# A change to a kernel

A Trainium2 kernel in raw Bass. Each change is traced through the code before it is run; then its result is given, and at the end why.

## The inputs

The reference program's inputs, by name, type and shape:

~~~text
x: float32 [8, 100, 512]
ctx_1024: float32 [8, 722, 512]
mask_BxS2_bk0: bool [8, 722]
L0_ffn_gate: float32 [512, 16]
L0_ffn_W1: float32 [16, 512, 1024]
L0_ffn_b1: float32 [16, 1024]
L0_ffn_W2: float32 [16, 1024, 512]
L0_ffn_b2: float32 [16, 512]
L1_xattn_ln_x_g: float32 [512]
L1_xattn_ln_x_b: float32 [512]
L1_xattn_ln_l_g: float32 [512]
L1_xattn_ln_l_b: float32 [512]
L1_xattn_q_gamma: float32 [64]
L1_xattn_k_gamma: float32 [64]
L1_xattn_W_q: float32 [512, 512]
L1_xattn_W_kv: float32 [512, 1024]
L1_xattn_W_out: float32 [512, 512]
L1_xattn_b_out: float32 [512]
L1_ffn_Wg: float32 [4, 512]
L1_ffn_bg: float32 [4]
L1_ffn_Wi: float32 [2048, 512]
L1_ffn_Wo: float32 [512, 2048]
L1_ffn_A: float32 [4, 4, 512]
L1_ffn_B: float32 [4, 2048, 4]
~~~

## The kernel

This version passes the check below. Parts that the changes do not touch are left out, as marked.

~~~python
import numpy as np
import concourse.bass as bass
from concourse import mybir
from contextlib import ExitStack
FP32 = mybir.dt.float32
BF16 = mybir.dt.bfloat16
I32 = mybir.dt.int32
U32 = mybir.dt.uint32
ALU = mybir.AluOpType
ACT = mybir.ActivationFunctionType
AX = mybir.AxisListType.X
B, S, D = 8, 100, 512
C = 722
P = 128
KD = D // P
# ... lines 16 to 21 left out
NB = P // B
BL = -(-C // NB)
SK = 1
ST = S + SK * (NB - 1)
PAD = ST - S
CP = NB * BL
E_N, H = 16, 1024
HJ = H // P
# ... lines 30 to 39 stand in the diff
    used = []
    def clear():
        nc.clear_and_free_semaphores(used)
        nc.all_engine_barrier()
    ctx.callback(clear)
    def sb(name, shape, dt=FP32):
        return ctx.enter_context(nc.sbuf_tensor(name, shape, dt))
    def pb(name, shape):
# ... lines 48 to 50 left out
        bank = ctx.enter_context(nc.psum_tensor(name, [P, 512], FP32))[0:shape[0], 0:n]
        return bank if len(shape) == 2 else bank.rearrange("p (a b) -> p a b", b=shape[2])
    def sem(name):
        used.append(nc.alloc_semaphore(name))
        return used[-1]
    return sb, pb, sem
def make_linker(eng, sem):
    def link(ins):
        sem[1] += 1
        ins.then_inc(sem[0], 1)
        eng.wait_ge(sem[0], sem[1])
# ... lines 62 to 65 left out
def distances(nc, io, res):
    ctx = ExitStack()
    with ctx:
        sb, pb, sem = allocator(nc, ctx)
        x_sb, ident = res["x"], res["ident"]
        ones = res["ones"]
# ... lines 72 to 85 left out
        ds = sb("ds", [P, 2, CT, ST])
# ... lines 87 to 89 left out
        pa = [pb(f"pa{i}", [P, CT]) for i in range(2)]
# ... lines 91 to 94 left out
        tp_ok, xt_ok, lens_ok, bb_mm, bb_ok = sem("tp_ok"), sem("xt_ok"), sem("lens_ok"), sem("bb_mm"), sem("bb_ok")
# ... lines 96 to 108 left out
        m0, m_in, lower0, tri_ok, kept_ok, rk_ok = (sem(n) for n in ("m0", "m_in", "lower0", "tri_ok", "kept_ok", "rk_ok"))
# ... lines 110 to 127 left out
        def store(act, b):
            act.wait_ge(ds_ok, b + 1)
            act.dma_start(res["dist"][b, 0:WHOLE * CT, :].rearrange("(p t) j -> p t j", t=CT),
                         ds[0:WHOLE, b % 2, :, :]).then_inc(ds_out[b % 2], 16)
            act.dma_start(res["dist"][b:b + 1, WHOLE * CT:C, :], ds[WHOLE:WHOLE + 1, b % 2, 0:MORE, :]).then_inc(ds_out[b % 2], 16)
# ... lines 133 to 157 left out
        def _(pool):
# ... lines 159 to 163 left out
            pool.affine_select(out=ident[:, :], in_=ident[:, :], compare_op=ALU.not_equal, fill=1.0, base=0,
                               pattern=[[-1, P]], channel_multiplier=1).then_inc(id1, 1)
# ... lines 166 to 168 left out
            pool.affine_select(out=lower[:, :], in_=lower[:, :], compare_op=ALU.is_gt, fill=0.0, base=0,
                               pattern=[[1, P]], channel_multiplier=-1).then_inc(tri_ok, 1)
# ... lines 171 to 176 left out
            for b in range(B):
                pool.affine_select(out=res["edge"][:, 0:1], in_=res["edge"][:, 0:1], compare_op=ALU.not_equal, fill=0.0, base=-NB * b,
                                   pattern=[[0, 1]], channel_multiplier=1).then_inc(edge_set, 1)
                pool.affine_select(out=res["edge"][:, b + 1:b + 2], in_=res["edge"][:, b + 1:b + 2], compare_op=ALU.not_equal, fill=1.0,
                                   base=-(NB * b + NB - 1), pattern=[[0, 1]], channel_multiplier=1).then_inc(edge_set, 1)
# ... lines 182 to 279 left out
        def _(pe):
            pe.wait_ge(id1, 1)
            pe.wait_ge(on, 1)
            def turn(b):
                pe.wait_ge(xl_ok, b + 1)
                if b >= 2:
                    pe.wait_ge(xt_ok, b - 1)
                for k in range(KD):
                    ins = pe.transpose(tp[b % 2][:, k, 0:S], xl[:, b, k * P:(k + 1) * P], ident[0:S, 0:S])
                ins.then_inc(tp_ok, 1)
# ... lines 290 to 341 left out
def warp(nc, io, res):
    ctx = ExitStack()
    with ctx:
        sb, pb, sem = allocator(nc, ctx)
        ctx_rows, fill, ident = res["ctx_rows"], res["fill"], res["ident"]
# ... lines 347 to 351 left out
        NC, NO = 2 * BL + 1, 2 * BL + 2
        code = res["reach_mem"][:, 0:ST * NC // 2 + 1].bitcast(BF16)[:, 0:ST * NC].rearrange("p (s c) -> p s c", c=NC)
# ... lines 354 to 369 left out
        idxf, t128, base = sb("idxf", [P, B]), sb("t128", [P, B]), sb("base_k", [P, B])
# ... lines 371 to 494 left out
        def gather(pool):
            for b in range(B):
                pool.indirect_dma_start(out=kept[:, b, :], out_offset=None, in_=io["ctx"].rearrange("b c d -> (b c) d"),
                                        in_offset=bass.IndirectOffsetOnAxis(ap=res["idx_k"][:, b:b + 1], axis=0)).then_inc(g_in[b], 16)
# ... lines 499 to 522 left out
        def turn_rows(pe, n):
            pe.wait_ge(unit_ok, n + 1)
            if n:
                pe.wait_ge(ln_ok, n)
            for k in range(KD):
                ins = pe.transpose(turned_x[:, k * P:(k + 1) * P], kept[:, n, k * P:(k + 1) * P], ident[:, :])
            ins.then_inc(t1_mm, 1)
        def keep_rows_T(act, n):
# ... lines 531 to 533 left out
            for k in range(KD):
                ins = act.activation(lnT[n % 2][:, k, :], turned_x[:, k * P:(k + 1) * P], ACT.Identity,
                                     scale=vec_w[:, 0, k:k + 1], bias=vec_w[:, 1, k:k + 1])
            ins.then_inc(ln_ok, 1)
        def products(pe, n, parts):
# ... lines 539 to 546 left out
            for i in parts:
                bank, c, k = (kbank, vbank)[i // KD][u], i // KD * D, i % KD
# ... lines 549 to 646 left out
        def _(sp):
            def rows(b):
# ... lines 649 to 785 left out
        ins = dve.bn_stats(stats[:, i, :], src[:, i, :])
    link(ins)
    for i in range(n):
        ins = dve.bn_aggr(mv[:, i, :], stats[:, i, :])
    link(ins)
def route(nc, io, res):
    ctx = ExitStack()
    with ctx:
        sb, pb, sem = allocator(nc, ctx)
        x_sb, ctx_rows, ident, ones = res["x"], res["ctx_rows"], res["ident"], res["ones"]
        NPF = 2
        pathb = res["pathb"]
        pathf = res["cost_mem"][:, B * D:B * D + NPF * CT * S].rearrange("p (t s) -> p t s", s=S)
        gate_w = sb("gate_w", [P, KD, E_N])
        xn = res["cost_mem"][0:S, 0:B * D].rearrange("p (b d) -> p b d", d=D)
# ... lines 801 to 807 stand in the diff
        top, topi = sb("top", [S, B, 8]), sb("topi", [S, B, 8], U32)
        iota_e = sb("iota_e", [S, E_N])
        hot = sb("hot", [S, TOPK, B, E_N], BF16)
        chosen, upto, fresh = (sb(n, [S, E_N, B], BF16) for n in ("chosen", "upto", "fresh"))
# ... lines 812 to 819 stand in the diff
        in_tile = res["reach_mem"][0:S, 0:KB * P // 2].bitcast(BF16).rearrange("p (i j) -> p i j", j=P)
        spare = ctx_rows[0:S, :, :].rearrange("p t d -> p (t d)")[:, 0:3 * KB * NT].bitcast(BF16)
        same = spare[:, 0:KB * NT].rearrange("p (i t) -> p i t", t=NT)
        of_tile = spare[:, KB * NT:3 * KB * NT].rearrange("p (i c t) -> p i c t", c=2, t=NT)
# ... lines 824 to 829 stand in the diff
        ptab = pb("ptab", [P, 2 * NT])
        same_ok, row_ok, in_ok, gate_ok, tab_mm, gate_mm, idx_ok, kept_rows, pl_rd = (sem(n) for n in (
            "same_ok", "row_ok", "in_ok", "gate_ok", "tab_mm", "gate_mm", "idx_ok", "kept_rows", "pl_rd"))
        px_whole = [pb(f"px{i}", [P, D]) for i in range(2)]
        px = [whole[0:S, :] for whole in px_whole]
        pt = [pb(f"pt{i}", [P, KD, P]) for i in range(2)]
        pl = [pb(f"pl{i}", [S, E_N]) for i in range(2)]
        prank = pb("prank", [S, E_N, B])
        ptot = pt[0][0:S, 0, 0:E_N]
# ... lines 839 to 847 left out
        def _(sp):
# ... lines 849 to 855 left out
            sp.dma_start(res["W_first"], io["W1"][0].rearrange("(k p) h -> p k h", p=P)).then_inc(res["w1_in"][0], 16)
            sp.dma_start(res["W_second"], io["W2"][0].rearrange("(j p) d -> p j d", p=P)).then_inc(res["w2_in"][0], 16)
            for b in range(B):
                sp.wait_ge(xn_ok, b + 1)
                sp.dma_start(res["sum_d"][b * S:(b + 1) * S, :], x_sb[:, b, :]).then_inc(kept_rows, 16)
                sp.dma_start(res["xn_d"][b * S:(b + 1) * S, :], xn[:, b, :]).then_inc(kept_rows, 16)
            sp.wait_ge(kept_rows, 32 * B)
        @block.gpsimd
        def _(pool):
            pool.iota(iota_e[:, :], pattern=[[1, E_N]], base=0, channel_multiplier=0,
                      allow_small_or_imprecise_dtypes=True).then_inc(cs_ok, 1)
            pool.memset(before[:, :], 0.0).then_inc(cs0, 1)
            pool.memset(fresh[:, :, :], 1.0).then_inc(cs0, 1)
            pool.wait_ge(cs0, 2)
            pool.memset(fresh[:, :, 0:1], 0.0).then_inc(cs_ok, 1)
# ... lines 871 to 891 stand in the diff
            def along_path(b):
                pe.wait_ge(res["rows_in"][b], 32)
# ... lines 894 to 902 left out
            def turn(b):
                pe.wait_ge(xn_ok, b + 1)
                if b >= 2:
                    pe.wait_ge(xnT_ok, b - 1)
                for k in range(KD):
                    ins = pe.transpose(pt[b % 2][:, k, 0:S], xn[:, b, k * P:(k + 1) * P], ident[0:S, 0:S])
                ins.then_inc(pt_ok, 1)
# ... lines 910 to 939 left out
            pe.wait_ge(row_ok, B + 1)
# ... lines 941 to 953 left out
        def _(act):
            for b in range(1, B):
                store_path(act, res, b)
            def keep_T(b):
# ... lines 958 to 960 left out
                act.activation(xnT[b % 2][:, :, :], pt[b % 2][:, :, 0:S], ACT.Copy).then_inc(xnT_ok, 1)
# ... lines 962 to 970 left out
            act.wait_ge(same_ok, 1)
            act.activation(of_tile[:, :, 1, :], same, ACT.Copy, scale=row1[:, 0:1]).then_inc(row_ok, 1)
# ... lines 973 to 984 stand in the diff
                if b >= NPF:
                    dve.wait_ge(px_ok, b - NPF + 1)
# ... lines 987 to 999 left out
            def below_best(b):
                dve.tensor_scalar(logit[:, b, 0:E_N], pl[b % 2], top[:, b, 0:1], None, ALU.subtract).then_inc(pl_rd, 1)
            dve.wait_ge(cs_ok, NCONST)
            for b in range(B):
# ... lines 1004 to 1007 left out
                dve.tensor_tensor(x_sb[:, b, :], x_sb[:, b, :], px[b % 2][:, :], ALU.add).then_inc(x_ok, 1)
# ... lines 1009 to 1023 left out
            dve.tensor_tensor(logit[:, :, E_N:EXTRA], top[:, :, 0:TOPK], top[:, :, 0:1].broadcast_to([S, B, TOPK]), ALU.subtract).then_inc(sub_ok, 1)
            dve.wait_ge(rank_ok, 1)
            link(dve.tensor_tensor(beyond[:, :, :], ptot.unsqueeze(2).broadcast_to([S, E_N, MORE_TILES]),
                                   limits[:, :].unsqueeze(1).broadcast_to([S, E_N, MORE_TILES]), ALU.is_gt))
# ... lines 1028 to 1053 stand in the diff
            link(dve.tensor_tensor(share[:, :, :], prob[:, :, E_N:EXTRA].rearrange("p b k -> p k b"),
                                   lsum[:, :].unsqueeze(1).broadcast_to([S, TOPK, B]), ALU.mult))
            link(dve.tensor_reduce(tsum[:, :], share[:, :, :].rearrange("p k b -> p b k"), AX, ALU.add))
            link(dve.tensor_scalar(tsum[:, :], tsum[:, :], 1e-12, None, ALU.max))
            link(dve.reciprocal(tsum[:, :], tsum[:, :]))
            link(dve.tensor_tensor(share[:, :, :], share[:, :, :], tsum[:, :].unsqueeze(1).broadcast_to([S, TOPK, B]), ALU.mult))
# ... lines 1060 to 1064 left out
            for k in range(TOPK):
                n = slice(k * B, (k + 1) * B)
                dve.tensor_tensor(of_gate[:, n, :, :], same[:, n, :].unsqueeze(2).broadcast_to([S, B, 3, NT]),
                                  gpart[:, n, :].unsqueeze(3).broadcast_to([S, B, 3, NT]), ALU.mult).then_inc(gate_ok, 1)
            dve.wait_ge(gate_mm, 1)
# ... lines 1070 to 1218 stand in the diff
        sb, pb, sem = allocator(nc, ctx)
        x_sb, ident, lat, att = res["x"], res["ident"], res["lat"], res["att"]
        Wq, Wkv, Wo = res["Wq"], res["Wkv"], res["Wo"]
        vec, qk_scale, bout, gammas, kbias = res["vec"], res["qk_scale"], res["bout"], res["gammas"], res["kbias"]
        few, xn, xT, lowT, wb = res["few"], res["xn_f"], res["xT"], res["lowT"], res["wb"]
# ... lines 1224 to 1227 left out
        lnT, qT = res["xT"], sb("qT", [P, KD, XT])
# ... lines 1229 to 1232 left out
        room = res["tiles"][:, B:SLOT_TILES + 2, :].rearrange("p t d -> p (t d)")
        cuts = [0]
        def part(n):
# ... lines 1236 to 1244 left out
        bank = [pb(f"ba{i}", [P, D]) for i in range(8)]
# ... lines 1246 to 1251 left out
        (var_ok, root_ok, lat_ok, mean0, mean_set, t_mm, ln_ok, v_mm, v_ok, qk_mm, sq_ok, n_mm, inv_ok, unit_ok, pads) = (sem(n + "_l") for n in (
# ... lines 1253 to 1257 left out
            "wg_in", "xb_ok", "const_h", "wdiag_h", "low_h", "lt_mm_h", "lt_rd_h", "wb_mm_h"))
        wb_ok = [sem("wb_dve_h"), sem("wb_act_h")]
# ... lines 1260 to 1266 stand in the diff
        PB = HEADS // 2
        groups = [(g, i, m) for g in range(2) for i in range(2) for m in range(KD)]
# ... lines 1269 to 1273 left out
        def batch_at(p, first):
            b, r = (p - first) // PB, (p - first) % PB
            return b if r == 0 and 0 <= b < NORMED else None
        @block.sync
        def _(sp):
# ... lines 1279 to 1284 left out
            sp.dma_start(res["bgx"][:, 0:E_L], io["bg"].rearrange("(o e) -> o e", o=1).broadcast_to([S, E_L])).then_inc(w_in, 16)
            sp.wait_ge(t_mm, B)
# ... lines 1287 to 1320 left out
        def _(pe):
            def turn(b):
                pe.wait_ge(lat_ok, b + 1)
                if b >= 2:
                    pe.wait_ge(ln_ok, b - 1)
                for k in range(KD):
                    ins = pe.transpose(turn_b[b % 2][:, k * P:k * P + S], lat[:, b, k * P:(k + 1) * P], ident[0:S, 0:S])
                ins.then_inc(t_mm, 1)
# ... lines 1329 to 1367 left out
            def probs_T(p):
# ... lines 1369 to 1373 left out
                if batch_at(p, 3 * PB) is not None:
                    pe.wait_ge(xt_ok, batch_at(p, 3 * PB) + 1)
# ... lines 1376 to 1416 left out
            def logits(b, i):
# ... lines 1418 to 1421 left out
                pe.wait_ge(xt_ok, b + 1)
# ... lines 1423 to 1425 left out
            def low_T():
                pe.wait_ge(low_ok, 1)
                pe.wait_ge(pt_ok[0], PAIRS // 2)
                pe.wait_ge(xt_ok, NORMED - 1)
                for b in range(HB):
                    ins = pe.transpose(bank[0][:, b * S:(b + 1) * S], res["low"][:, b, :], ident[0:S, 0:S])
                ins.then_inc(lt_mm, 1)
            def spread_weights(k):
# ... lines 1434 to 1437 left out
                else:
                    pe.wait_ge(lt_ok, 1)
# ... lines 1440 to 1447 stand in the diff
            keep_awake(pe, sum_b, ident, 6)
            value_rows(0)
            turn(2)
            turn(3)
# ... lines 1452 to 1497 left out
        def _(act):
            def keep_T(b):
                if b == 0:
                    act.wait_ge(res["vec_in"], 48)
                act.wait_ge(t_mm, b + 1)
                for k in range(KD):
                    ins = act.activation(lnT[:, k, b * S:(b + 1) * S], turn_b[b % 2][:, k * P:k * P + S], ACT.Identity,
                                         scale=vec[:, 2, k:k + 1], bias=vec[:, 3, k:k + 1])
                ins.then_inc(ln_ok, 1)
            def keep_values(b):
                act.wait_ge(v_mm, b + 1)
                act.activation(att[0:S, b, :], val_b[b % 2][0:S, :], ACT.Copy).then_inc(v_ok, 1)
# ... lines 1510 to 1528 left out
            def keep_probs(p):
# ... lines 1530 to 1532 left out
                act.activation(prT[p % 2][:, :, :], bp[p % 2], ACT.Copy).then_inc(pt_ok[1], 1)
            def keep_sums(b):
# ... lines 1535 to 1537 left out
                act.activation(oT[:, :, :], bo[b % 2][:, :].rearrange("p (k s) -> p k s", k=KD)[:, :, 0:S], ACT.Copy).then_inc(ot_ok, 1)
# ... lines 1539 to 1705 left out
def full_batches(io, res, sb, sem, bank, spare_cols):
    NT = CT + 1
# ... lines 1708 to 1710 left out
    FIRST_T = 512 // S
    ident, x_sb = res["ident"], res["x"]
# ... lines 1713 to 1715 left out
    spare = [res["tiles"][:, B + i * NT:B + (i + 1) * NT, :] for i in range(3)]
    rows = spare[0]
# ... lines 1718 to 1727 left out
    bias, sc, pr = (res["shared"][0:S, i * NKD:(i + 1) * NKD] for i in range(3))
    ssq, rn, half = sb("ssq_d", [P, HEADS]), sb("rn_d", [P, HEADS]), sb("half_d", [P, HEADS])
    low, least, total, rtot = sb("low_d", [S, 2]), sb("least_d", [S, 1]), sb("total_d", [S, HEADS]), sb("rtot_d", [S, HEADS])
    took = sem("took_d")
    bt, b0, b1, p0, p1, bo = bank[0:6]
# ... lines 1733 to 1736 left out
    def each_full(eng, body, first=None):
# ... lines 1738 to 1760 left out
            def turn(work):
                n[0] += 1
                pe.wait_ge(dve_turn, STEPS * r + n[0])
                work().then_inc(pe_turn, 1)
# ... lines 1765 to 1817 left out
        def first():
            pool.memset(half[:, :], -0.5).then_inc(hset, 1)
            pool.wait_ge(hset, 1)
# ... lines 1821 to 1828 left out
        def first():
            dve.memset(rows[:, CT - 1, :], 0.0)
            dve.memset(rstd[:, :], 1.0)
            dve.drain()
            dve.sem_inc(batch_done, 1)
# ... lines 1834 to 1965 left out
class head_parts:
    def __init__(self, res):
        self.res = res
        self.sub_ok, self.exp_ok = res["head_sub"], res["head_exp"]
    def rows(self, name, g):
# ... lines 1971 to 2013 left out
def feed_forward(nc, io, res):
    ctx = ExitStack()
    with ctx:
        sb, pb, sem = allocator(nc, ctx)
        x_sb, ident, ones = res["x"], res["ident"], res["ones"]
        Wi, xn, xT, lowT, wb = res["Wi"], res["xn_f"], res["xT"], res["lowT"], res["wb"]
        tiles = res["tiles"]
# ... lines 2021 to 2027 left out
        NBK, NPAIR = 4, FJ
        BACK_AT = FJ // 2 + 2
        bank = [pb(f"bf{i}", [P, 512]) for i in range(NBK)]
        acc = [pb(f"acc{i}", [P, 512]) for i in range(4)]
        turned = [bank[2 * (BACK_AT + b - 1) % NBK] for b in range(B // 2)] + bank
# ... lines 2033 to 2078 left out
        def _(pe):
# ... lines 2080 to 2114 left out
            def base(i):
# ... lines 2116 to 2123 left out
            def second(i):
                g, f = i // FJ, i % FJ
                r = 64 * (i % 2) + 32
                pe.wait_ge(read1, i + 1)
                pe.matmul(bank[i % NBK][:, 0:NT4], Bt[r:r + ER, f * P:(f + 1) * P], lowT[r:r + ER, g * NT4:(g + 1) * NT4],
                          start=False, stop=True, skip_group_check=True).then_inc(d_mm, 1)
# ... lines 2130 to 2175 left out
        def _(dve):
# ... lines 2177 to 2206 left out
            def finish(b):
                dve.wait_ge(back_mm, b + 1)
                dve.tensor_tensor(x_sb[:, b, :], x_sb[:, b, :], turned[b][0:S, :], ALU.add).then_inc(acc_rd, 1)
# ... lines 2210 to 2225 left out
def build(nc, io, scratch):
    ctx = ExitStack()
    with ctx:
        sb, pb, sem = allocator(nc, ctx)
        res = dict(scratch)
# ... lines 2231 to 2247 stand in the diff
        res["x_back"] = [sem(f"x_back{b}") for b in range(B)]
        res["c_in"] = sem("c_in")
        res["rows_in"] = [sem(f"rows_in{b}") for b in range(B)]
# ... lines 2251 to 2254 left out
        with ExitStack() as rows:
            res["cost_mem"] = rows.enter_context(nc.sbuf_tensor("cost_mem", [P, (BL + 1) * ST], FP32))
            distances(nc, io, res)
            res["reach_mem"] = rows.enter_context(nc.sbuf_tensor("reach_mem", [P, (ST + 1) * (BL + 1)], FP32))
            res["ctx_rows"] = rows.enter_context(nc.sbuf_tensor("ctx_rows", [P, B * CT, D], FP32))
# ... lines 2260 to 2266 left out
        res["att"] = sb("att", [P, B, D])
        res["tiles"] = sb("tiles", [P, SLOT_TILES + 2, KD * P])
# ... lines 2269 to 2271 left out
        first, second = res["W_first"], res["W_second"]
# ... lines 2273 to 2277 left out
def kernel(**inputs):
# ... lines 2279 to 2301 left out
    io = {n: nc.dram_tensor("in_" + n, a.shape, _mybir.dt.from_np(a.dtype), kind="ExternalInput").ap() for n, a in arrays.items()}
    io["out"] = nc.dram_tensor("out", (8, 100, 512), FP32, kind="ExternalOutput").ap()
    sc = {"dist": nc.dram_tensor("dist", (8, CP, ST), FP32, kind="Internal").ap(),
          "xn_d": nc.dram_tensor("xn_d", (XT, D), FP32, kind="Internal").ap(),
          "sum_d": nc.dram_tensor("sum_d", (XT + P, D), FP32, kind="Internal").ap(),
          "k_d": nc.dram_tensor("k_d", (8, P, D), FP32, kind="Internal").ap(),
          "v_d": nc.dram_tensor("v_d", (8, P, D), FP32, kind="Internal").ap(),
          "path": nc.dram_tensor("path", (8, CP, ST), BF16, kind="Internal").ap()}
# ... lines 2310 to 2312 left out
~~~

## The check

Each version is built for the chip and then run in the instruction-level simulator with its race detector on. The run must end, and the outputs must be finite and agree with the reference within bounds. A version can fail by a data race, a semaphore race, a deadlock, NaN or inf, wrong values, a read of memory that it has not written, or a refusal by the build. The simulator fills memory that was never written with NaN and refuses most reads of bytes that still belong to an earlier tile.

## Change 1, to the kernel above

~~~diff
--- before.py
+++ after.py
@@ -30,10 +30,14 @@
 TOPK = 3
 SLOT_TILES = B * S * TOPK // P + E_N
 XT = B * S
+Q = P // 2
+DQ = D // 2
+CHUNKS = 66
+CHUNK_BITS = 6
 KC = P
 NK = KC + S
 NG = 3
-NTB = SLOT_TILES + NG
+NTB = CHUNKS + NG
 BIG = 1e30
 EPS = 1e-5
 def allocator(nc, ctx):
@@ -801,7 +805,7 @@
         stats, mv, rstd = sb("stats_c", [S, B, 6]), sb("mv_c", [S, B, 2]), sb("rstd_c", [S, B])
         xnT = [res["xg_sb"][:, i, 0:KD * S].rearrange("p (k s) -> p k s", k=KD) for i in range(2)]
         EXTRA = E_N + TOPK
-        MORE_TILES = -(-XT // P) - 1
+        MORE_TILES = -(-XT // Q) - 2
         logit, prob = sb("logit", [S, B, EXTRA]), sb("prob", [S, B, EXTRA])
         lsum, tsum = sb("lsum", [S, B]), sb("tsum", [S, B])
         share = sb("share", [S, TOPK, B])
@@ -812,8 +816,9 @@
         before, all_rows = sb("before", [S, S], BF16), sb("all_rows", [S, S], BF16)
         limits, beyond = sb("limits", [S, MORE_TILES]), sb("beyond", [S, E_N, MORE_TILES])
         ntile, tiles_to, one_e = sb("ntile", [S, E_N]), sb("tiles_to", [S, E_N + 1]), sb("one_e", [S, E_N])
+        more_to = sb("more_to", [S, E_N + 1])
         slot, picked = sb("slot", [S, B, E_N]), sb("picked", [S, TOPK, B * E_N])
-        KB, NT = TOPK * B, SLOT_TILES
+        KB, NT = TOPK * B, CHUNKS
         slotf = sb("slotf", [S, KB])
         sloti, tnum = sb("sloti", [S, KB], I32), sb("tnum", [S, KB], I32)
         within = sb("within", [S, KB], BF16)
@@ -824,6 +829,7 @@
         of_gate = spare[:, 3 * KB * NT:6 * KB * NT].rearrange("p (i c t) -> p i c t", c=3, t=NT)
         tile0, slot0 = sb("tile0", [S, NT], BF16), sb("slot0", [S, P], BF16)
         row1, dump = sb("row1", [S, 1]), sb("dump", [P, 1])
+        half_at, half_no = sb("half_at", [P, 1]), sb("half_no", [P, 1])
         gpart = sb("gpart", [S, KB, 3], BF16)
         grest = sb("grest", [S, KB])
         code, where_to = sb("code", [P, NT]), sb("where_to", [P, NT])
@@ -871,21 +877,21 @@
             pool.affine_select(out=before[:, :], in_=before[:, :], compare_op=ALU.is_gt, fill=-1.0, base=0,
                                pattern=[[1, S]], channel_multiplier=-1).then_inc(cs_ok, 1)
             pool.memset(all_rows[:, :], 1.0).then_inc(cs_ok, 1)
-            pool.iota(limits[:, :], pattern=[[P, MORE_TILES]], base=P, channel_multiplier=0,
+            pool.iota(limits[:, :], pattern=[[Q, MORE_TILES]], base=2 * Q, channel_multiplier=0,
                       allow_small_or_imprecise_dtypes=True).then_inc(cs_ok, 1)
             pool.iota(tile0[:, :], pattern=[[1, NT]], base=0, channel_multiplier=0,
                       allow_small_or_imprecise_dtypes=True).then_inc(cs_ok, 1)
-            pool.iota(slot0[:, :], pattern=[[1, P]], base=0, channel_multiplier=0,
+            pool.iota(slot0[:, :], pattern=[[0, 2], [1, Q]], base=0, channel_multiplier=0,
                       allow_small_or_imprecise_dtypes=True).then_inc(cs_ok, 1)
-            pool.iota(row1[:, :], pattern=[[0, 1]], base=1, channel_multiplier=1,
+            pool.iota(row1[:, :], pattern=[[0, 1]], base=2, channel_multiplier=2,
                       allow_small_or_imprecise_dtypes=True).then_inc(cs_ok, 1)
-            pool.iota(dump[:, :], pattern=[[0, 1]], base=XT + S + 1, channel_multiplier=1,
+            pool.iota(dump[:, :], pattern=[[0, 1]], base=2 * (XT + S + 1), channel_multiplier=1,
                       allow_small_or_imprecise_dtypes=True).then_inc(cs_ok, 1)
             pool.memset(res["gidx"][:, NT:NTB], 0).then_inc(cs_ok, 1)
             pool.wait_ge(idx_ok, 1)
             pool.wait_ge(kept_rows, 32 * B)
             for i in range(2):
-                pool.indirect_dma_start(out=res["xg_sb"][:, i, :], out_offset=None, in_=res["xn_d"],
+                pool.indirect_dma_start(out=res["xg_sb"][:, i, 0:DQ], out_offset=None, in_=half_rows(res["xn_d"]),
                                         in_offset=bass.IndirectOffsetOnAxis(ap=res["gidx"][:, i:i + 1], axis=0)).then_inc(res["xg_in"][i], 16)
         @block.tensor
         def _(pe):
@@ -973,12 +979,16 @@
             by_batch = same.rearrange("p (k b) t -> p b k t", b=B)
             batch_of = of_tile.rearrange("p (k b) c t -> p c b k t", b=B)
             for b in range(B):
-                act.activation(batch_of[:, 0, b, :, :], by_batch[:, b, :, :], ACT.Copy, scale=float(S * (b + 1))).then_inc(row_ok, 1)
+                act.activation(batch_of[:, 0, b, :, :], by_batch[:, b, :, :], ACT.Copy, scale=float(2 * S * (b + 1))).then_inc(row_ok, 1)
         @block.vector
         def _(dve):
             link = make_linker(dve, res["dve_chain"])
-            dve.memset(one_e[:, :], 1.0)
+            dve.memset(one_e[:, :], 2.0)
             dve.memset(tiles_to[:, 0:1], 0.0)
+            dve.memset(more_to[:, 0:1], 0.0)
+            for h in range(2):
+                dve.memset(half_no[h * Q:(h + 1) * Q, :], float(h))
+                dve.memset(half_at[h * Q:(h + 1) * Q, :], float(h - 2 * (S + 1)))
             def widen(b):
                 n, m = b * CT, b % NPF * CT
                 dve.wait_ge(path_in[b], 32)
@@ -1028,26 +1038,28 @@
             link(dve.tensor_reduce(ntile[:, :], beyond[:, :, :], AX, ALU.add))
             link(dve.tensor_tensor_scan(tiles_to[:, 1:E_N + 1], one_e[:, :], ntile[:, :], 0.0, ALU.add, ALU.add))
             dve.wait_ge(rank_ok, 2)
-            link(dve.scalar_tensor_tensor(slot[:, :, :].rearrange("p b e -> p e b"), tiles_to[:, 0:E_N].unsqueeze(2).broadcast_to([S, E_N, B]), float(P),
+            link(dve.scalar_tensor_tensor(slot[:, :, :].rearrange("p b e -> p e b"), tiles_to[:, 0:E_N].unsqueeze(2).broadcast_to([S, E_N, B]), float(Q),
                                           prank[:, :, :], ALU.mult, ALU.add))
             link(dve.tensor_tensor(picked[:, :, :], hot[:, :, :, :].rearrange("p k b e -> p k (b e)"),
                                    slot[:, :, :].rearrange("p b e -> p (b e)").unsqueeze(1).broadcast_to([S, TOPK, B * E_N]), ALU.mult))
             link(dve.tensor_reduce(slotf[:, :], picked[:, :, :].rearrange("p k (b e) -> p (k b) e", e=E_N), AX, ALU.add))
             link(dve.tensor_copy(sloti[:, :], slotf[:, :]))
-            link(dve.tensor_scalar(tnum[:, :], sloti[:, :], 7, None, ALU.logical_shift_right))
-            dve.scalar_tensor_tensor(within[:, :], tnum[:, :], -float(P), slotf[:, :], ALU.mult, ALU.add)
+            link(dve.tensor_scalar(tnum[:, :], sloti[:, :], CHUNK_BITS, None, ALU.logical_shift_right))
+            dve.scalar_tensor_tensor(within[:, :], tnum[:, :], -float(Q), slotf[:, :], ALU.mult, ALU.add)
             dve.tensor_tensor(same, tile0[:, :].unsqueeze(1).broadcast_to([S, KB, NT]),
                               tnum[:, :].unsqueeze(2).broadcast_to([S, KB, NT]), ALU.is_equal).then_inc(same_ok, 1)
             dve.wait_ge(same_ok, 1)
             for k in range(TOPK):
                 dve.tensor_tensor(in_tile[:, k * B:(k + 1) * B, :], slot0[:, :].unsqueeze(1).broadcast_to([S, B, P]),
                                   within[:, k * B:(k + 1) * B].unsqueeze(2).broadcast_to([S, B, P]), ALU.is_equal).then_inc(in_ok, 1)
+            link(dve.tensor_tensor_scan(more_to[:, 1:E_N + 1], ones[0:S, 0:E_N], ntile[:, :], 0.0, ALU.add, ALU.add))
             dve.tensor_copy(res["table"][:, 0:E_N + 1], tiles_to[:, :])
+            dve.tensor_copy(res["table"][:, E_N + 1:2 * (E_N + 1)], more_to[:, :])
             dve.wait_ge(tab_mm, 1)
             link(dve.tensor_reduce(code[:, :], ptab[:, :].rearrange("p (c t) -> p t c", t=NT), AX, ALU.add))
-            dve.tensor_scalar(res["gidx"][:, 0:NT], code[:, :], -float(S + 1), 0.0, ALU.add, ALU.max).then_inc(idx_ok, 1)
+            dve.tensor_scalar(res["gidx"][:, 0:NT], code[:, :], half_at[:, 0:1], half_no[:, 0:1], ALU.add, ALU.max).then_inc(idx_ok, 1)
             link(dve.tensor_scalar(where_to[:, :], code[:, :], 0.0, dump[:, 0:1], ALU.is_equal, ALU.mult))
-            dve.scalar_tensor_tensor(res["oidx"][:, 0:NT], code[:, :], -float(S + 1), where_to[:, :], ALU.add, ALU.add)
+            dve.scalar_tensor_tensor(res["oidx"][:, 0:NT], code[:, :], half_at[:, 0:1], where_to[:, :], ALU.add, ALU.add)
             dve.wait_ge(exp_ok, 1)
             link(dve.tensor_reduce(lsum[:, :], prob[:, :, 0:E_N], AX, ALU.add))
             link(dve.reciprocal(lsum[:, :], lsum[:, :]))
@@ -1070,149 +1082,236 @@
             dve.tensor_reduce(res["gate_s"][:, 0:NT], pgate.rearrange("p (c t) -> p t c", t=NT), AX, ALU.add)
 INNER, HEADS, DH = 512, 8, 64
 NKD = C + S
+def half_rows(rows):
+    return rows.rearrange("r (h d) -> (r h) d", h=2)
 def expert_parts(io, res, sb, sem, bank):
     x_sb, ident = res["x"], res["ident"]
     W1 = [res["W_first"], res["shared"][:, 0:KD * H].rearrange("p (k h) -> p k h", h=H)]
     W2 = [res["W_second"], res["shared"][:, KD * H:2 * KD * H].rearrange("p (j d) -> p j d", d=D)]
+    HH, JH = H // 2, HJ // 2
     b1 = sb("b1", [P, E_N * HJ])
-    pieces = res["att"]
-    b2 = [pieces[:, 4 + u, :] for u in range(2)]
-    xgT, xg = res["tiles"], res["xg_sb"]
-    hT = pieces[:, 0:2, :].rearrange("p t d -> p (t d)").rearrange("p (j s) -> p j s", s=P)
-    raw, y = pieces[:, 2, :], pieces[:, 3, :]
-    from_row, to_row = sb("from_row", [P, 1], I32), sb("to_row", [P, 1], I32)
-    NH = 4
-    ph = [bank[i][:, 0:P] for i in range(NH)]
-    py = bank[4]
-    ptx = bank[5:7]
+    pieces, xg = res["att"], res["xg_sb"]
+    hT = pieces[:, 0, :].rearrange("p (j s) -> p j s", s=Q)
+    pre = pieces[:, 1, :]
+    raw, y_last, y_more = pieces[:, 2, 0:DQ], pieces[:, 2, DQ:D], pieces[:, 3, 0:DQ]
+    b2 = [pieces[:, 4, u * DQ:(u + 1) * DQ] for u in range(2)]
+    xT = pieces[:, 5, 0:KD * Q].rearrange("p (k s) -> p k s", s=Q)
+    first_rows, rows = xg[:, 0, 0:DQ], xg[:, 1, 0:DQ]
+    from_row, to_more, to_last = (sb(n, [P, 1], I32) for n in ("from_row", "to_more", "to_last"))
+    pa = [bank[0][:, 0:DQ], bank[1][:, 0:DQ]]
+    pt, px, py = bank[2], bank[3][:, 0:DQ], bank[4][:, 0:DQ]
     w1_in, w2_in, xg_in = res["w1_in"], res["w2_in"], res["xg_in"]
     b1_in, x_back = sem("b1_in"), res["x_back"]
-    xt_mm, xt_ok, h_mm, relu_ok, y_mm, py_rd, raw_ok, y_ok, y_out, y_free = (sem(n) for n in (
-        "xt_mm", "xt_okd", "h_mm", "relu_ok", "y_mm", "py_rd", "raw_ok", "y_ok", "y_out", "y_free"))
+    a_mm, a_rd, h_ok = ([sem(f"{n}{i}") for i in range(2)] for n in ("a_mm", "a_rd", "h_ok"))
+    xt_mm, xt_ok, t_mm, y_mm, py_rd, y_ok = (sem(n) for n in ("xt_mm", "xt_okd", "t_mm_e", "y_mm", "py_rd", "y_ok"))
+    last_out, more_out = sem("last_out"), sem("more_out")
     from_ok, to_ok = sem("from_ok"), sem("to_ok")
     took = sem("took_e")
-    first_tile = res["table"]
-    def tiles_of(eng, e):
-        a = eng.value_load(first_tile[0:1, bass.ds(e, 1)], min_val=0, max_val=SLOT_TILES - 1)
-        b = eng.value_load(first_tile[0:1, bass.ds(e + 1, 1)], min_val=1, max_val=SLOT_TILES)
+    first_chunk = res["table"]
+    def chunks_of(eng, e):
+        a = eng.value_load(first_chunk[0:1, bass.ds(e, 1)], min_val=0, max_val=CHUNKS - 2)
+        b = eng.value_load(first_chunk[0:1, bass.ds(e + 1, 1)], min_val=2, max_val=CHUNKS)
+        return a, b
+    def earlier_more(eng, e):
+        a = eng.value_load(first_chunk[0:1, bass.ds(e + (E_N + 1), 1)], min_val=0, max_val=CHUNKS - E_N)
+        b = eng.value_load(first_chunk[0:1, bass.ds(e + (E_N + 2), 1)], min_val=1, max_val=CHUNKS - E_N)
         return a, b
     def expert_sp(sp):
         def bias(e, u):
-            sp.dma_start(b2[u][:, :], io["b2"][bass.ds(e, 1), :].broadcast_to([P, D])).then_inc(w2_in[u], 16)
-        def load(e, u):
+            for h in range(2):
+                sp.dma_start(b2[u][h * Q:(h + 1) * Q, :], io["b2"][bass.ds(e, 1), h * DQ:(h + 1) * DQ].broadcast_to([Q, DQ])).then_inc(w2_in[u], 16)
+        def first(e, u):
             sp.dma_start(W1[u][:, :, :], io["W1"][bass.ds(e, 1), :, :].rearrange("o (k p) h -> p (o k) h", p=P)).then_inc(w1_in[u], 16)
+        def second(e, u):
             sp.dma_start(W2[u][:, :, :], io["W2"][bass.ds(e, 1), :, :].rearrange("o (j p) d -> p (o j) d", p=P)).then_inc(w2_in[u], 16)
             bias(e, u)
         sp.dma_start(b1[:, :], io["b1T"]).then_inc(b1_in, 16)
         bias(0, 0)
-        load(1, 1)
+        first(1, 1)
+        second(1, 1)
         sp.dma_start(res["vec"][:, :, :], io["vec"]).then_inc(res["vec_in"], 16)
         sp.dma_start(res["gammas"][:, :], io["gammas"]).then_inc(res["vec_in"], 16)
         sp.dma_start(res["bout"][:, :], io["bout"].rearrange("(o d) -> o d", o=1).broadcast_to([S, D])).then_inc(res["vec_in"], 16)
         with sp.Fori(2, E_N - 1, 2) as e:
             for u in range(2):
-                done = sp.value_load(first_tile[0:1, bass.ds(e + (u - 1), 1)], min_val=1, max_val=SLOT_TILES)
+                done = sp.value_load(first_chunk[0:1, bass.ds(e + (u - 1), 1)], min_val=2, max_val=CHUNKS)
+                sp.wait_ge(a_mm[1], done)
+                first(e + u, u)
                 sp.wait_ge(py_rd, done + 1)
-                load(e + u, u)
-        done = sp.value_load(first_tile[0:1, E_N - 1:E_N], min_val=1, max_val=SLOT_TILES)
+                second(e + u, u)
+        done = sp.value_load(first_chunk[0:1, E_N - 1:E_N], min_val=2, max_val=CHUNKS)
         sp.wait_ge(py_rd, done + 1)
         sp.dma_start(res["Wkv"], io["Wkv"].rearrange("(k p) n -> p k n", p=P)).then_inc(res["wkv_in"], 16)
         sp.dma_start(res["Wq"], io["Wq"].rearrange("(k p) n -> p k n", p=P)).then_inc(res["wq_in"], 16)
         sp.dma_start(res["Wo"], io["Wout"].rearrange("(k p) n -> p k n", p=P)).then_inc(res["wo_in"], 16)
-        last = sp.value_load(first_tile[0:1, E_N:E_N + 1], min_val=E_N, max_val=SLOT_TILES)
-        sp.wait_ge(y_free, last + 1)
+        more = sp.value_load(first_chunk[0:1, 2 * E_N + 1:2 * E_N + 2], min_val=E_N, max_val=CHUNKS - E_N)
+        sp.wait_ge(last_out, 16 * E_N + 16)
+        sp.wait_ge(more_out, 16 * more + 16)
+        sp.sem_inc(took, 1)
         for b in range(B):
             sp.dma_start(x_sb[:, b, :], res["sum_d"][b * S:(b + 1) * S, :]).then_inc(x_back[b], 16)
     def expert_pe(pe):
-        def turn(dst, src):
+        def first_layer(c, w, part):
+            pe.wait_ge(a_rd[part], c)
             for k in range(KD):
-                ins = pe.transpose(dst[:, k * P:(k + 1) * P], src[:, k * P:(k + 1) * P], ident[:, :])
+                for h in range(2):
+                    ins = pe.matmul(pa[part][h * Q:(h + 1) * Q, :], xT[:, k, :], w[:, k, h * HH + part * DQ:h * HH + (part + 1) * DQ],
+                                    start=k == 0, stop=k == KD - 1)
+            ins.then_inc(a_mm[part], 1)
+        def turn_rows(src):
+            for m in range(2):
+                ins = pe.transpose(px[:, m * P:(m + 1) * P], src[:, m * P:(m + 1) * P], ident[:, :])
             ins.then_inc(xt_mm, 1)
-        for i in range(2):
-            pe.wait_ge(xg_in[i], 16)
-            turn(ptx[i], xg[:, i, :])
-        with pe.Fori(0, E_N - 1, 2) as e:
+        def turn_hidden(c):
+            for part in range(2):
+                pe.wait_ge(a_rd[part], c)
+            pe.wait_ge(h_ok[0], JH * c)
+            pe.wait_ge(h_ok[1], JH * c)
+            for q in range(JH):
+                pe.transpose(pt[:, q * P:(q + 1) * P], pre[:, q * P:(q + 1) * P], ident[:, :]).then_inc(t_mm, 1)
+        def second_layer(c, w):
+            pe.wait_ge(py_rd, c)
+            for q in range(JH):
+                for i in range(2):
+                    j = i * JH + q
+                    pe.wait_ge(h_ok[i], JH * c + q + 1)
+                    for h in range(2):
+                        ins = pe.matmul(py[h * Q:(h + 1) * Q, :], hT[:, j, :], w[:, j, h * DQ:(h + 1) * DQ],
+                                        start=j == 0, stop=j == HJ - 1)
+            ins.then_inc(y_mm, 1)
+        def step(c, w1, w2):
+            pe.wait_ge(xt_ok, c + 1)
+            first_layer(c, w1, 0)
+            turn_hidden(c)
+            pe.wait_ge(xg_in[1], 16 * c + 16)
+            turn_rows(rows)
+            first_layer(c, w1, 1)
+            second_layer(c, w2)
+        pe.wait_ge(xg_in[0], 16)
+        turn_rows(first_rows)
+        pe.wait_ge(w1_in[0], 16)
+        pe.wait_ge(xt_ok, 1)
+        for part in range(2):
+            if part:
+                pe.wait_ge(xg_in[1], 16)
+                turn_rows(rows)
+            for k in range(KD):
+                for h in range(2):
+                    ins = pe.matmul(pa[part][h * Q:(h + 1) * Q, :], xT[:, k, :], W1[0][:, k, h * HH + part * DQ:h * HH + (part + 1) * DQ],
+                                    start=k == 0, stop=k == KD - 1)
+            ins.then_inc(a_mm[part], 1)
+        def expert(e, u, base):
+            c0, c1 = chunks_of(pe, e)
+            pe.wait_ge(w2_in[u], 24 * base + 48)
+            with pe.Fori(c0 + 1, c1) as c:
+                step(c, W1[u], W2[u])
+            pe.wait_ge(w1_in[1 - u], 8 * base + 16 + 16 * u)
+            step(c1, W1[1 - u], W2[u])
+        with pe.Fori(0, E_N - 3, 2) as e:
             for u in range(2):
-                t0, t1 = tiles_of(pe, e + u)
-                with pe.Fori(t0, t1) as w:
-                    pe.wait_ge(w1_in[u], 8 * e + 16)
-                    pe.wait_ge(xt_ok, w + 1)
-                    for j in range(HJ + 2):
-                        if j < HJ:
-                            pe.wait_ge(relu_ok, 8 * w + j + 1)
-                            for k in range(KD):
-                                ins = pe.matmul(ph[j % NH][:, :], W1[u][:, k, j * P:(j + 1) * P],
-                                                xgT[:, bass.ds(w, 1), k * P:(k + 1) * P].rearrange("p o t -> p (o t)"), start=k == 0, stop=k == KD - 1)
-                            ins.then_inc(h_mm, 1)
-                        if j >= 2:
-                            if j == 2:
-                                pe.wait_ge(w2_in[u], 16 * e + 32)
-                                pe.wait_ge(py_rd, w + 1)
-                            pe.wait_ge(relu_ok, 8 * w + j - 2 + 1 + NH)
-                            ins = pe.matmul(py[:, :], hT[:, j - 2, :], W2[u][:, j - 2, :], start=j == 2, stop=j == HJ + 1)
-                            if j == HJ + 1:
-                                ins.then_inc(y_mm, 1)
-                        if j == 4:
-                            pe.wait_ge(xg_in[2], 16 * w + 16)
-                            pe.wait_ge(xt_ok, w + 2)
-                            turn(ptx[0], xg[:, 2, :])
+                expert(e + u, u, e)
+        expert(E_N - 2, 0, E_N - 2)
+        c0, c1 = chunks_of(pe, E_N - 1)
+        pe.wait_ge(w2_in[1], 24 * (E_N - 2) + 48)
+        with pe.Fori(c0 + 1, c1) as c:
+            step(c, W1[1], W2[1])
+        turn_hidden(c1)
+        second_layer(c1, W2[1])
+        pe.wait_ge(xg_in[1], 16 * c1 + 16)
+        pe.sem_inc(xt_mm, 1)
+        pe.sem_inc(a_mm[0], 1)
+        pe.sem_inc(a_mm[1], 1)
     def expert_act(act):
-        for i in range(2):
-            act.wait_ge(xt_mm, i + 1)
-            act.copy(xgT[:, i, :], ptx[i][:, :]).then_inc(xt_ok, 1)
+        def keep_rows(c):
+            act.wait_ge(xt_mm, c + 2)
+            act.wait_ge(a_mm[1], c + 1)
+            act.copy(xT.rearrange("p (h m) s -> p m h s", h=2), px.rearrange("p (m h s) -> p m h s", m=2, h=2)).then_inc(xt_ok, 1)
+        act.sem_inc(h_ok[0], JH)
+        act.wait_ge(xt_mm, 1)
+        act.copy(xT.rearrange("p (h m) s -> p m h s", h=2), px.rearrange("p (m h s) -> p m h s", m=2, h=2)).then_inc(xt_ok, 1)
+        act.wait_ge(a_mm[0], 1)
+        act.copy(pre[:, 0:DQ], pa[0]).then_inc(a_rd[0], 1)
+        keep_rows(0)
         act.wait_ge(b1_in, 16)
-        act.memzero(hT[:, 0, :]).then_inc(relu_ok, NH)
         with act.Fori(0, E_N - 1, 2) as e:
             for u in range(2):
-                t0, t1 = tiles_of(act, e + u)
-                with act.Fori(t0, t1) as w:
-                    for j in range(HJ):
-                        act.wait_ge(h_mm, 8 * w + j + 1)
-                        act.activation(hT[:, j, :], ph[j % NH][:, :], ACT.Relu,
-                                       bias=b1[:, bass.ds((e + u) * HJ + j, 1)]).then_inc(relu_ok, 1)
-                        if j == 5:
-                            act.wait_ge(xt_mm, w + 3)
-                            act.copy(xgT[:, bass.ds(w + 2, 1), :].rearrange("p o t -> p (o t)"), ptx[0][:, :]).then_inc(xt_ok, 1)
+                c0, c1 = chunks_of(act, e + u)
+                with act.Fori(c0 + 1, c1 + 1) as c:
+                    for q in range(JH):
+                        act.wait_ge(t_mm, JH * c - JH + q + 1)
+                        act.activation(hT[:, q, :], pt[:, q * P:q * P + Q], ACT.Relu,
+                                       bias=b1[:, bass.ds((e + u) * HJ + q, 1)]).then_inc(h_ok[0], 1)
+                    act.wait_ge(a_mm[0], c + 1)
+                    act.copy(pre[:, 0:DQ], pa[0]).then_inc(a_rd[0], 1)
+                    keep_rows(c)
     def expert_dve(dve):
+        def keep_second(c):
+            dve.wait_ge(a_mm[1], c + 1)
+            dve.tensor_copy(pre[:, DQ:D], pa[1]).then_inc(a_rd[1], 1)
+        def hidden(c, e):
+            for q in range(JH):
+                dve.wait_ge(t_mm, JH * c - JH + q + 1)
+                dve.tensor_scalar(hT[:, JH + q, :], pt[:, q * P + Q:(q + 1) * P], b1[:, bass.ds(e * HJ + JH + q, 1)], 0.0,
+                                  ALU.add, ALU.max).then_inc(h_ok[1], 1)
+        def output(c, u, y, y_out, before):
+            dve.wait_ge(y_mm, c)
+            dve.tensor_tensor(raw, py, b2[u], ALU.add).then_inc(py_rd, 1)
+            dve.wait_ge(py_rd, c + 1)
+            dve.wait_ge(y_out, before)
+            dve.tensor_scalar(y, raw, res["gate_s"][:, bass.ds(c - 1, 1)], None, ALU.mult).then_inc(y_ok, 1)
         dve.sem_inc(py_rd, 1)
-        dve.sem_inc(y_ok, 1)
+        dve.sem_inc(h_ok[1], JH)
         kb = res["kbias"]
         dve.tensor_scalar(kb[:, :, 0:KC], res["fill"][:, :, :], -BIG, BIG, ALU.mult, ALU.add)
         dve.memset(kb[:, :, KC:NK], 0.0)
+        dve.wait_ge(b1_in, 16)
+        keep_second(0)
         with dve.Fori(0, E_N - 1, 2) as e:
             for u in range(2):
-                t0, t1 = tiles_of(dve, e + u)
-                with dve.Fori(t0, t1) as w:
-                    dve.wait_ge(w2_in[u], 16 * e + 32)
-                    dve.wait_ge(y_ok, w + 1)
-                    dve.sem_inc(took, 1)
-                    dve.wait_ge(y_mm, w + 1)
-                    dve.tensor_tensor(raw[:, :], py[:, :], b2[u][:, :], ALU.add).then_inc(py_rd, 1)
-                    dve.wait_ge(py_rd, w + 2)
-                    dve.wait_ge(y_free, w + 1)
-                    dve.tensor_scalar(y[:, :], raw[:, :], res["gate_s"][:, bass.ds(w, 1)], None, ALU.mult).then_inc(y_ok, 1)
+                m0, m1 = earlier_more(dve, e + u)
+                dve.wait_ge(w2_in[u], 24 * e + 48)
+                with dve.Fori(m0 + 1, m1 + 1) as m:
+                    hidden(m + e + u, e + u)
+                    keep_second(m + e + u)
+                    output(m + e + u, u, y_more, more_out, 16 * m)
+                hidden(m1 + e + u + 1, e + u)
+                keep_second(m1 + e + u + 1)
+                output(m1 + e + u + 1, u, y_last, last_out, 16 * e + 16 * u + 16)
     def expert_pool(pool):
-        last = pool.value_load(first_tile[0:1, E_N:E_N + 1], min_val=E_N, max_val=SLOT_TILES)
-        pool.indirect_dma_start(out=xg[:, 2, :], out_offset=None, in_=res["xn_d"],
-                                in_offset=bass.IndirectOffsetOnAxis(ap=res["gidx"][:, 2:3], axis=0)).then_inc(xg_in[2], 16)
-        pool.sem_inc(y_free, 1)
-        with pool.Fori(0, last) as w:
-            pool.wait_ge(xt_mm, w + 3)
-            pool.tensor_copy(from_row[:, :], res["gidx"][:, bass.ds(w + 3, 1)]).then_inc(from_ok, 1)
-            pool.tensor_copy(to_row[:, :], res["oidx"][:, bass.ds(w, 1)]).then_inc(to_ok, 1)
-            pool.wait_ge(from_ok, w + 1)
+        def gather(c):
+            pool.wait_ge(xt_mm, c + 2)
+            pool.tensor_copy(from_row[:, :], res["gidx"][:, bass.ds(c + 2, 1)]).then_inc(from_ok, 1)
+            pool.wait_ge(from_ok, c)
             pool.sem_inc(took, 1)
-            pool.indirect_dma_start(out=xg[:, 2, :], out_offset=None, in_=res["xn_d"],
-                                    in_offset=bass.IndirectOffsetOnAxis(ap=from_row[:, 0:1], axis=0)).then_inc(xg_in[2], 16)
-            pool.wait_ge(to_ok, w + 1)
+            pool.indirect_dma_start(out=rows, out_offset=None, in_=half_rows(res["xn_d"]),
+                                    in_offset=bass.IndirectOffsetOnAxis(ap=from_row[:, 0:1], axis=0)).then_inc(xg_in[1], 16)
+        def scatter(c, y, to_row, y_out):
+            pool.wait_ge(y_ok, c)
+            pool.tensor_copy(to_row[:, :], res["oidx"][:, bass.ds(c - 1, 1)]).then_inc(to_ok, 1)
+            pool.wait_ge(to_ok, c)
             pool.sem_inc(took, 1)
-            pool.wait_ge(y_ok, w + 2)
-            pool.sem_inc(took, 1)
-            pool.indirect_dma_start(out=res["sum_d"], out_offset=bass.IndirectOffsetOnAxis(ap=to_row[:, 0:1], axis=0),
-                                    in_=y[:, :], in_offset=None, compute_op=ALU.add).then_inc(y_out, 16)
-            pool.wait_ge(y_out, 16 * w + 16)
-            pool.sem_inc(y_free, 1)
-    return y_free, expert_sp, expert_pe, expert_act, expert_pool, expert_dve
+            pool.indirect_dma_start(out=half_rows(res["sum_d"]), out_offset=bass.IndirectOffsetOnAxis(ap=to_row[:, 0:1], axis=0),
+                                    in_=y, in_offset=None, compute_op=ALU.add).then_inc(y_out, 16)
+        pool.sem_inc(last_out, 16)
+        pool.sem_inc(more_out, 16)
+        pool.wait_ge(xt_mm, 2)
+        pool.indirect_dma_start(out=rows, out_offset=None, in_=half_rows(res["xn_d"]),
+                                in_offset=bass.IndirectOffsetOnAxis(ap=res["gidx"][:, 2:3], axis=0)).then_inc(xg_in[1], 16)
+        with pool.Fori(0, E_N - 1, 2) as e:
+            for u in range(2):
+                m0, m1 = earlier_more(pool, e + u)
+                with pool.Fori(m0 + 1, m1 + 1) as m:
+                    gather(m + e + u)
+                    pool.wait_ge(last_out, 16 * e + 16 * u + 16)
+                    pool.wait_ge(more_out, 16 * m0 + 16)
+                    pool.sem_inc(took, 1)
+                    scatter(m + e + u, y_more, to_more, more_out)
+                gather(m1 + e + u + 1)
+                scatter(m1 + e + u + 1, y_last, to_last, last_out)
+        every = pool.value_load(first_chunk[0:1, E_N:E_N + 1], min_val=2 * E_N, max_val=CHUNKS)
+        pool.wait_ge(xg_in[1], 16 * every + 32)
+        pool.sem_inc(took, 1)
+    return last_out, expert_sp, expert_pe, expert_act, expert_pool, expert_dve
 def attend(nc, io, res):
     ctx = ExitStack()
     with ctx:
@@ -1260,7 +1359,7 @@
         mv_ok, rs_step, rs_ok, xn_ok, x_mm, xt_ok, l_mm, lg_ok = (sem(n + "_n") for n in (
             "mv", "rs_step", "rs", "xn", "x_mm", "xt", "l_mm", "lg"))
         head = head_parts(res)
-        y_free, expert_sp, expert_pe, expert_act, expert_pool, expert_dve = expert_parts(io, res, sb, sem, bank)
+        last_out, expert_sp, expert_pe, expert_act, expert_pool, expert_dve = expert_parts(io, res, sb, sem, bank)
         full_sp, full_pe, full_act, full_pool, full_dve = full_batches(io, res, sb, sem, bank, qT[:, :, :].rearrange("p k n -> p (k n)"))
         block = ctx.enter_context(nc.Block())
         PAIRS = B * HEADS // 2
@@ -1440,8 +1539,7 @@
                 pe.matmul(bank[1 - k][:, 0:NH2], res["ones"][0:S, :], res["wdiag"][k].rearrange("p b s -> p (b s)"), start=True, stop=True).then_inc(wb_mm, 1)
             expert_pe(pe)
             full_pe(pe)
-            last = pe.value_load(res["table"][0:1, E_N:E_N + 1], min_val=E_N, max_val=SLOT_TILES)
-            pe.wait_ge(y_free, last + 1)
+            pe.wait_ge(last_out, 16 * E_N + 16)
             keep_awake(pe, sum_b, ident, 25)
             turn(0)
             turn(1)
@@ -2231,17 +2329,18 @@
         res["x"] = sb("x_res", [S, B, D])
         res["ident"] = sb("ident", [P, P])
         res["ones"] = sb("ones", [P, P])
-        res["gidx"], res["oidx"], res["gate_s"] = sb("gidx", [P, NTB], I32), sb("oidx", [P, NTB], I32), sb("gate_s", [P, NTB])
         res["idx_k"], res["pos"] = sb("idx_k", [P, B], I32), sb("pos_k", [P, CT, B])
         res["fill"] = sb("fill", [S, B, KC], BF16)
         res["edge"] = sb("edge", [P, B + 1])
         res["xg_sb"] = sb("xg_sb", [P, NG, D])
+        res["gidx"], res["oidx"] = (res["xg_sb"][:, 2, i * NTB:(i + 1) * NTB].bitcast(I32) for i in range(2))
+        res["gate_s"] = res["xg_sb"][:, 2, 2 * NTB:3 * NTB]
         res["Wmem"] = sb("Wmem", [P, 2 * KD * H])
         res["W_first"] = res["Wmem"][:, 0:KD * H].rearrange("p (k h) -> p k h", h=H)
         res["W_second"] = res["Wmem"][:, KD * H:2 * KD * H].rearrange("p (j d) -> p j d", d=D)
         res["w1_in"], res["w2_in"] = [sem(f"w1_in{u}") for u in range(2)], [sem(f"w2_in{u}") for u in range(2)]
         res["xg_in"] = [sem(f"xg_in{i}") for i in range(NG)]
-        res["table"] = sb("table", [S, E_N + 2], I32)
+        res["table"] = sb("table", [S, 2 * (E_N + 1)], I32)
         res["flag"], res["runs"], res["few"] = sb("flags", [P, B + 1], I32), sb("runs_n", [P, B + 1], I32), sb("few", [P, B])
         res["wi_in"], res["head_sub"], res["head_exp"] = sem("wi_in"), sem("head_sub"), sem("head_exp")
         res["wkv_in"], res["wq_in"], res["wo_in"], res["vec_in"] = sem("wkv_att"), sem("wq_att"), sem("wo_att"), sem("vec_in")
~~~

### Trace

1. The diff, hunk by hunk.
 - Constants: Q=64, DQ=256, CHUNKS=66, CHUNK_BITS=6, NTB 37 to 69.
 - Route tables: MORE_TILES 6 to 11, `more_to`, NT 34 to 66, `half_at`, `half_no`.
 - Route iotas: `limits`, `slot0`, `row1`, `dump`; the gathers become half rows into `xg_sb[:, i, 0:DQ]`.
 - Vector part of route: `one_e`=2, shift 6, `table` in two parts, `gidx`/`oidx` through `half_at`.
 - `expert_parts` rewritten: banks 0 to 4, new buffers in `att`, semaphores `a_mm`, `a_rd`, `h_ok`, `t_mm`, `last_out`, `more_out`.
 - `attend`: the PE tail waits on `last_out`.
 - `build`: `gidx`, `oidx`, `gate_s` move into `xg_sb[:, 2]`; `table` becomes [S, 34].

2. Does 66 chunks suffice? An expert takes max(2, ceil(n/64)). With three experts holding 2400 rows and 13 empty: 26 + 3 + floor(2397/64)=37, total 66. It fits. Each expert has 1+ntile "more" chunks and one "last", so `more_to` ends at most at 50 = CHUNKS-E_N.

3. Index arithmetic. Token p of batch b gives code 200(b+1)+2(p+1); `half_at` is h-202; the sum is 2(100b+p)+h, the right half row. The factors 200 to 1600 and even row numbers to 200 are exact in bf16. An empty slot gives `gidx`=h, and `oidx` = 1802+p+h-202 = 1600+p+h, at most 1728 of 1856. In bounds, and unique inside one scatter.

4. Moved storage. 3*69=207 of 512 columns in slot 2; `xnT` and both gathers use slots 0 and 1. Pool writes columns NT:NTB, DVE the others, before use. `gather(66)` reads column 68, the last. Any use of slot 2 on left-out lines is not visible. `spare` needs 3*24*66=4752 floats, inside `ctx_rows`. `ptab` needs 132 columns.

5. Layout. `xT` index k=2h+m matches d=256h+128m+p. `pa[part]` partition 64h+s holds hidden 512h+256part+j; the transposes yield j=4h+q, as `hT`, `b1` and W2 expect. The two h groups of one bank lie in different quadrants, and the Trainium skill's PSUM page makes the zero region bank by quadrant, so the second start leaves the first group's bits.

6. Weights. W2 plus two biases are 48 per expert: `24 * base + 48` is right. For W1, `8 * base + 16 + 16 * u` gives 16 for expert 1 and 32 for expert 2. `sp.wait_ge(a_mm[1], done)` covers the last use of W1, and `py_rd` at done+1 covers W2 and b2.

7. Gather chain. `xg_in[1]` is 16 from route, 32 from column 2; step 1 waits for 32. `gather(c)` waits `xt_mm` >= c+2 and brings 16(c+2). For the end T, PE has made T+1 turns, then waits 16T+16 and adds one; `gather(T)` proceeds, and Pool waits 16T+32. No deadlock.

8. Hidden chain. ACT overwrites `pre[:, 0:DQ]` only after `t_mm` reached 4c; DVE likewise for the other half. `turn_hidden(c)` waits both `h_ok` at 4c, so the old `pt` is read. `hT` for c+1 depends on transposes issued after `second_layer(c)`, and matmuls complete in order. The buffers close.

9. Does bank 2 stay with one engine at a time? `pe.transpose(pt[:, q * P:(q + 1) * P], ...).then_inc(t_mm, 1)` fires per q. After q=0, `t_mm`=1 at c=1: ACT's `act.wait_ge(t_mm, JH * c - JH + q + 1)` passes and it reads columns 0:64 on all 128 partitions, while PE writes columns 128:256 of the same bank and DVE, waiting on the same value, reads columns 64:128. The guard, `h_ok` at 4c, stands before the first transpose of the set. Nothing orders PE's q=1 write with ACT's q=0 read, nor ACT's read with DVE's. The PSUM page says any two engines on one bank and quadrant collide, disjoint columns and read against read included. The removed code used `ph[j % NH]`, four banks, with `relu_ok` releasing each before its next write.

10. Do scatters overlap in DRAM? Before a "more" scatter Pool waits `last_out` at 16(e+u)+16 and `more_out` at 16*m0+16, so earlier experts are done. DVE's `output(..., more_out, 16 * m)` serialises "more" chunks. The "last" scatter waits only `y_ok`, and its DVE output waits `last_out`, not `more_out`. So the expert's final "more" accumulate and its "last" accumulate can be in flight together on `sum_d`. Token rows differ. For an expert with at most 64 rows, both chunks have empty slots at the same p, hence the same dump rows 1600+p+h. That overlap depends on the routing; the removed code waited `y_out` after each scatter.

11. ACT's tail. At c=T it copies `pa[0]` (bank 0) and `px` (bank 3) after PE's `sem_inc`s. PE next waits only `last_out`, reached through DVE and Pool, not through those copies. `xt_ok` T+2 and `a_rd[0]` T+1 are never waited for by PE in the printed expert code. PE's next writes go to attention banks whose names are assigned on left-out lines, and full-batch waits are also left out, so this remains a possibility.

12. Reuse of `to_more`, `to_last`, `from_row`: each rewrite follows a wait that implies the previous DMA finished (`more_out` or `last_out` through `y_ok`, `xg_in` through `xt_mm`). SP waits both output semaphores before reloading `x_sb`.

13. Weighing. Arithmetic, counts and buffers close. Left open are bank 2 shared by PE, ACT and DVE on every chunk, met first and on every expert; the unordered accumulates; and ACT's tail reads. All are of one kind, unordered accesses. Whether disjoint columns of a bank count in the detector is the doubt that remains. The forecast is a data race, with the bank 2 conflict first.

Verdict before the run: it fails with a data race (chance of passing: 42 in 100).

### Result

The version failed with a data race.

~~~text
PsumBankConflict: PSUM bank conflict (core 0): Activation READ(ba2) and the earlier PE WRITE(ba2) both use PSUM bank 2, partitions 0-31, and nothing orders them: the earlier instruction is PE instruction #926 and engine Activation is only synchronized with PE instructions through #923.
Prior Instruction I-5039 :  PE Matmult out=[dt.float32@ba2_set+384:[[512, 128], [1, 128]]] in=[dt.float32@ident_set:[[128, 128], [1, 128]], dt.float32@att_set+896:[[4096, 128], [1, 128]]] start_tensor_calc=True stop_tensor_calc=True is_transpose=True tile_size=(128, 128) tile_position=(0, 0)  update:S[t_mm_e]++1
Current Instruction I-7147 : ACT Activation out=[dt.float32@att_set:[[4096, 128], [1, 64]]] in=[dt.float32@ba2_set:[[512, 128], [1, 64]], dt.float32@b1_set:R[Activation_tmp_7145][[128, 128], [1, 1]], 1, 0] func=ActivationFunctionType.Relu  update:S[h_ok0]++1
~~~

## Why change 1 failed

Another version passed the same check. Against the failing version (the hunks that bear on the fault; one other is left out):

~~~diff
--- before.py
+++ after.py
@@ -1099,12 +1099,13 @@
     first_rows, rows = xg[:, 0, 0:DQ], xg[:, 1, 0:DQ]
     from_row, to_more, to_last = (sb(n, [P, 1], I32) for n in ("from_row", "to_more", "to_last"))
     pa = [bank[0][:, 0:DQ], bank[1][:, 0:DQ]]
-    pt, px, py = bank[2], bank[3][:, 0:DQ], bank[4][:, 0:DQ]
+    pt, px, py = bank[2:4], bank[4][:, 0:DQ], bank[5][:, 0:DQ]
+    turned = [(i, n, half, (2 * i + n) + JH * half) for i in range(2) for n in range(2) for half in range(2)]
     w1_in, w2_in, xg_in = res["w1_in"], res["w2_in"], res["xg_in"]
     b1_in, x_back = sem("b1_in"), res["x_back"]
     a_mm, a_rd, h_ok = ([sem(f"{n}{i}") for i in range(2)] for n in ("a_mm", "a_rd", "h_ok"))
     xt_mm, xt_ok, t_mm, y_mm, py_rd, y_ok = (sem(n) for n in ("xt_mm", "xt_okd", "t_mm_e", "y_mm", "py_rd", "y_ok"))
-    last_out, more_out = sem("last_out"), sem("more_out")
+    last_out, more_out, zeros = sem("last_out"), sem("more_out"), sem("zeros_e")
     from_ok, to_ok = sem("from_ok"), sem("to_ok")
     took = sem("took_e")
     first_chunk = res["table"]
@@ -1167,17 +1168,18 @@
                 pe.wait_ge(a_rd[part], c)
             pe.wait_ge(h_ok[0], JH * c)
             pe.wait_ge(h_ok[1], JH * c)
-            for q in range(JH):
-                pe.transpose(pt[:, q * P:(q + 1) * P], pre[:, q * P:(q + 1) * P], ident[:, :]).then_inc(t_mm, 1)
+            for i in range(2):
+                for n in range(2):
+                    q = 2 * i + n
+                    ins = pe.transpose(pt[i][:, n * P:(n + 1) * P], pre[:, q * P:(q + 1) * P], ident[:, :])
+                ins.then_inc(t_mm, 1)
         def second_layer(c, w):
             pe.wait_ge(py_rd, c)
-            for q in range(JH):
-                for i in range(2):
-                    j = i * JH + q
-                    pe.wait_ge(h_ok[i], JH * c + q + 1)
-                    for h in range(2):
-                        ins = pe.matmul(py[h * Q:(h + 1) * Q, :], hT[:, j, :], w[:, j, h * DQ:(h + 1) * DQ],
-                                        start=j == 0, stop=j == HJ - 1)
+            for i, n, half, j in turned:
+                pe.wait_ge(h_ok[i], JH * c + 2 * n + half + 1)
+                for h in range(2):
+                    ins = pe.matmul(py[h * Q:(h + 1) * Q, :], hT[:, j, :], w[:, j, h * DQ:(h + 1) * DQ],
+                                    start=j == 0, stop=j == HJ - 1)
             ins.then_inc(y_mm, 1)
         def step(c, w1, w2):
             pe.wait_ge(xt_ok, c + 1)
@@ -1237,10 +1239,11 @@
             for u in range(2):
                 c0, c1 = chunks_of(act, e + u)
                 with act.Fori(c0 + 1, c1 + 1) as c:
-                    for q in range(JH):
-                        act.wait_ge(t_mm, JH * c - JH + q + 1)
-                        act.activation(hT[:, q, :], pt[:, q * P:q * P + Q], ACT.Relu,
-                                       bias=b1[:, bass.ds((e + u) * HJ + q, 1)]).then_inc(h_ok[0], 1)
+                    act.wait_ge(t_mm, 2 * c - 1)
+                    for i, n, half, j in turned[0:JH]:
+                        act.activation(hT[:, j, :], pt[0][:, n * P + half * Q:n * P + (half + 1) * Q], ACT.Relu,
+                                       bias=b1[:, bass.ds((e + u) * HJ + j, 1)]).then_inc(h_ok[0], 1)
+                    act.wait_ge(t_mm, 2 * c)
                     act.wait_ge(a_mm[0], c + 1)
                     act.copy(pre[:, 0:DQ], pa[0]).then_inc(a_rd[0], 1)
                     keep_rows(c)
@@ -1249,9 +1252,9 @@
             dve.wait_ge(a_mm[1], c + 1)
             dve.tensor_copy(pre[:, DQ:D], pa[1]).then_inc(a_rd[1], 1)
         def hidden(c, e):
-            for q in range(JH):
-                dve.wait_ge(t_mm, JH * c - JH + q + 1)
-                dve.tensor_scalar(hT[:, JH + q, :], pt[:, q * P + Q:(q + 1) * P], b1[:, bass.ds(e * HJ + JH + q, 1)], 0.0,
+            dve.wait_ge(t_mm, 2 * c)
+            for i, n, half, j in turned[JH:]:
+                dve.tensor_scalar(hT[:, j, :], pt[1][:, n * P + half * Q:n * P + (half + 1) * Q], b1[:, bass.ds(e * HJ + j, 1)], 0.0,
                                   ALU.add, ALU.max).then_inc(h_ok[1], 1)
         def output(c, u, y, y_out, before):
             dve.wait_ge(y_mm, c)
~~~

PE puts four transposes of one chunk into one bank. `pe.transpose(pt[:, q * P:(q + 1) * P], pre[:, q * P:(q + 1) * P], ident[:, :]).then_inc(t_mm, 1)` counts each, and ACT's `act.wait_ge(t_mm, JH * c - JH + q + 1)` starts reading after the first. The message fits exactly. The read covers 64 columns from the start of `ba2`, so q=0. The write is at `ba2_set+384` from `att_set+896`, which is 512+384, so q=3. #926 is q=3 and #923 is q=0, the only transpose ACT has waited for.

The deciding rule is the PSUM page's, and the message applies it: two engines on one bank and quadrant must be ordered even at disjoint columns. The passing kernel was protected by `ph[j % NH]` over four banks with `pe.wait_ge(relu_ok, 8 * w + j + 1)`.

The repair cures it. `pt` becomes `bank[2:4]`, `ins.then_inc(t_mm, 1)` follows the last transpose of each bank, ACT reads `pt[0]` after `2 * c - 1`, and DVE reads `pt[1]` after `2 * c`. ACT and DVE therefore no longer share a bank either. The next chunk's transposes still wait for both `h_ok`.

A chip would be harmed where the accesses coincide: the PSUM page measures error 1004 and wrong data for a colliding reader (not run for this kernel).

The trace in hindsight. Step 9 decided it. It took the q=1 write against the q=0 read; the message names q=3 against q=0, under the same missing order.

Step 2, "total 66", is false. An expert holds at most 800 rows, so three hold 13 chunks each: 39+26=65, and 66 is only a bound. Step 10, "at most 64 rows", is false: with exactly 64 the first chunk has no empty slot, so fewer than 64 is needed.

The result settles step 13's doubt: disjoint columns of a bank do count. No printed hunk of the passing version changes step 10's overlap, but one hunk is left out and the new `zeros` semaphore is used in none of the printed ones; the pass does not settle the overlap for a chip. Step 11 rested on left-out lines, and its "PE next waits only `last_out`" is false: `full_pe(pe)` is printed before that wait, and the full batches use `bank[0:6]`. The same tail copies remain in the passing version, with `px` in another bank.

To carry over. When several matmul outputs are packed into one PSUM bank and each is signalled separately, check whether a reader released by an early signal can run while TensorE still writes other columns of that bank.
